# A change to a kernel

A Trainium2 kernel in raw Bass. Each change is traced through the code before it is run; then its result is given, and at the end why.

## The inputs

From the reference program:

~~~python
kernel_name = 'mk_macaron_d2_jaxref_r8_82a42d'
~~~

The reference program's inputs, by name, type and shape:

~~~text
L0_attn_x: float32 [8, 1024, 128]
L0_attn_Wq: float32 [128, 128]
L0_attn_Wk: float32 [128, 128]
L0_attn_Wv: float32 [128, 128]
L0_attn_Wo: float32 [128, 128]
L0_ffn_router_w: float32 [8, 128]
L0_ffn_lora_down: float32 [8, 16, 128]
L0_ffn_lora_up: float32 [8, 128, 16]
L1_attn_W_DQ: float32 [128, 32]
L1_attn_b_DQ: float32 [32]
L1_attn_W_UQ: float32 [32, 1024]
L1_attn_b_UQ: float32 [1024]
L1_attn_W_DKV: float32 [128, 32]
L1_attn_b_DKV: float32 [32]
L1_attn_W_UK: float32 [32, 1024]
L1_attn_b_UK: float32 [1024]
L1_attn_W_UV: float32 [32, 1024]
L1_attn_b_UV: float32 [1024]
L1_attn_W_QR: float32 [32, 256]
L1_attn_b_QR: float32 [256]
L1_attn_W_KR: float32 [128, 32]
L1_attn_b_KR: float32 [32]
L1_attn_W_O: float32 [1024, 128]
L1_attn_b_O: float32 [128]
L1_ffn_weight: float32 [128, 128]
L1_ffn_bias: float32 [128]
~~~

## The kernel

This version passes the check below. Parts that the changes do not touch are left out, as marked.

~~~python
import itertools
from contextlib import ExitStack
import numpy as np
import concourse.bass as bass
from concourse import mybir
F32 = mybir.dt.float32
F32R = mybir.dt.float32r
BF16 = mybir.dt.bfloat16
F8 = mybir.dt.float8e4
I32 = mybir.dt.int32
ALU = mybir.AluOpType
ACT = mybir.ActivationFunctionType
AX_X = mybir.AxisListType.X
P = 128
B, T, C = 8, 1024, 128
NT = T // P
HALF = T // 2
LN_EPS = 1e-5
E, R = 8, 16
W = 64
H0, D0 = 16, 8
NB = T // W
HB = NB // 2
REP = 4
# ... lines 25 to 31 stand in the diff
NQ = C // QB
FP6_UNIT = 2.0 ** 6
NH, DK, DC, DR = 8, 128, 32, 32
KR = DC + DR
QR = 3 * DC
QUARTER = T // 4
SCALE1 = 1.0 / float(np.sqrt(DK + DR))
class Count:
    def __init__(self, sem):
        self.sem, self.n, self.value = sem, 0, {}
    def up(self, key):
        self.n += 1
        self.value[key] = self.n
        return self.sem, 1
    def at(self, key):
        return self.sem, self.value.get(key, 1)
# ... lines 48 to 53 left out
class Engine:
    def __init__(self, engine):
        self.engine, self.seen = engine, {}
    def wait_ge(self, sem, value):
        if self.seen.get(sem.name, 0) < value:
            self.seen[sem.name] = value
            self.engine.wait_ge(sem, value)
# ... lines 61 to 73 left out
        self.tensor_reduce, self.scalar_tensor_tensor = engine.tensor_reduce, engine.scalar_tensor_tensor
        self.bn_stats, self.bn_aggr = engine.bn_stats, engine.bn_aggr
class GpSimdE(Engine):
    def __init__(self, engine):
        super().__init__(engine)
        self.tensor_copy, self.memset = engine.tensor_copy, engine.memset
        self.tensor_tensor, self.tensor_scalar = engine.tensor_tensor, engine.tensor_scalar
STAGES = "awbcmd"
def last_norm(stage, b):
    if b >= 2:
# ... lines 84 to 139 stand in the diff
Q_BUFS, P_BUFS = 3, 8
def low_rank_plan():
    U = B * NH
    PARTS = {"query": 3, "shift": 2, "o": 2, "turn": 2, "cq": 3, "key": 3, "const": 2, "value": 2,
             "back": 2, "proj": 2}
    had, banks = {}, itertools.cycle((6, 7))
    def begin(item):
        j = next(banks)
        before = had.get(j)
        had[j] = item
        return [item, j, before, 1]
    def prepare(b):
        return ([(kind, b, i) for kind in ("turn", "cq", "key") for i in range(2)]
                + [("const", b, 0), ("value", b, 0)])
    def regular(g):
        for kind, i, at in (("query", 0, -15), ("query", 1, -11), ("shift", 0, -6), ("shift", 1, -2), ("o", 0, 15)):
            u, rest = divmod(g - at, NT)
# ... lines 157 to 161 left out
    opening = []
    for item in [("bias", 0, 0)] + prepare(0):
        if item[0] == "bias":
            opening.append(((item, None, None), 1))
            continue
        run = begin(item)
        for part in range(1, PARTS[item[0]] + 1):
            opening.append((tuple(run[:3]), part))
    steps, running, waiting = [], [], []
    g = -PIPELINE
    while g < NT * U + 10 or running or waiting:
        early, late = [], []
        b, r = divmod(g, NT * NH)
        if 0 <= b < B - 1:
            if r < 8:
                early.append(((("norm", b + 1, r + 1), None, None), 1))
            elif r == 8:
                early.append(((("bias", b + 1, 0), None, None), 1))
                waiting += prepare(b + 1)
        if r == (9 if b < B else 7) and 1 <= b <= B:
            waiting += [("back", b - 1, i) for i in range(4)] + [("proj", b - 1, i) for i in range(2)]
        for run in running:
# ... lines 184 to 186 left out
        item = regular(g)
        if item is None and waiting and (g % NT in (0, 3, 4) or g >= NT * U):
            item = waiting.pop(0)
        if item:
            run = begin(item)
# ... lines 192 to 196 left out
def build_program(nc, x_in, w128, w_mla, w64, w33, w1, consts, spread_in, out):
    ctx = ExitStack()
    with ctx:
        def sb(name, shape, dt, where=ctx):
            return where.enter_context(nc.sbuf_tensor(name, shape, dt))
# ... lines 202 to 204 left out
        def signal(name):
            counts.append(Count(new_sem(name)))
            return counts[-1]
        pair = [ctx.enter_context(nc.psum_tensor(f"pair{i}", [P, 1024], F32)) for i in range(4)]
        def bank(j):
            return pair[j // 2][:, (j % 2) * 512:(j % 2) * 512 + 512]
        x = sb("x", [P, B * NT, C], F32)
        yT = sb("yT", [P, B, PADT], F32)
# ... lines 213 to 230 left out
        up_gated = sb("up_gated", [P, 2, C], F32)
        w_mix = sb("w_mix", [P, B, C], F32)
# ... lines 233 to 235 left out
        eye = cst[:, 0:P]
        mask_any, mask_first = cst[:, P:2 * P], cst[:, 2 * P:3 * P]
        o = 3 * P
        slots = cst[:, o:o + 1], cst[:, o + 1:o + 2]
# ... lines 240 to 242 left out
        at = [0]
# ... lines 244 to 248 left out
        lora_down = cut(C)
        lora_up = cut(C)
        w_qk = cut(P), cut(P)
        wv = cut(P)
        w_dq = cut(QR)
        w_keys = cut(P)
        b_keys = cut(1)
        w_ffn = cut(C)
        b_dq = Wt[0:QR, at[0]:at[0] + 1]
        wo0 = Wt64[:, :].rearrange("p (a n) -> p a n", a=2)
        w_qr = Wt33[:, :].rearrange("p (h i) -> p h i", h=NH)
        b_ffn, b_o, b_dkv = Wt1[:, 0:C], Wt1[:, C:2 * C], Wt1[:, 2 * C:2 * C + DC]
        win = ExitStack()
        queries = sb("queries", [P, 2, QUADS, HB, 2, W], F32R, win)
        keys = sb("keys", [P, 2, QUADS, PADT], F32R, win)
# ... lines 264 to 278 stand in the diff
        w_uq = cut(NH * (QR + 2), Wm).rearrange("p (h i) -> p h i", h=NH)
        w_uk = cut(NH * (DC + 1), Wm).rearrange("p (h i) -> p h i", h=NH)
        w_uv = cut(NH * (DC + 1), Wm).rearrange("p (h i) -> p h i", h=NH)
        w_o = cut(NH * C, Wm).rearrange("p (h i) -> p h i", h=NH)
        nb = NT * NQ
        def quantised_tiles(label):
            with ExitStack() as own:
                tq = sb(f"{label}_tq", [P, 2, nb, QB], F32, own)
                q8 = sb(f"{label}_q8", [P, 2, nb, QB], F8, own)
                scale, rscale = (sb(f"{label}_{n}", [P, 2, nb], F32, own) for n in ("scale", "rscale"))
                xd = sb(f"{label}_xd", [P, 2, nb, QB], F32, own)
                xdT = sb(f"{label}_xdT", [P, 2, T], F32, own)
                return tq, q8, scale, rscale, xd, xdT
# ... lines 292 to 299 left out
        w_out = sb("w_out", [P, 2, C], F32, low)
        bo_row = sb("bo_row", [1, C], F32, low)
        bo_all = sb("bo_all", [P, C], F32, low)
# ... lines 303 to 325 left out
        S_BANKS, T_BANK, O_BANK = (0, 1, 2, 3), 4, 5
# ... lines 327 to 336 left out
        x_dve, x_pool = signal("x_updated_by_dve"), signal("x_updated_by_pool")
        turned, featured = signal("features_turned"), signal("features_copied")
# ... lines 339 to 343 left out
        def y_ready(stage, b):
            return (y_act if stage in "cd" and b >= 2 or stage == "m" and b else y_dve).at((stage, b))
        def norm_stats(e, stage, b, first, last):
            k = b % 2
            if first == 0:
                e.wait_ge(*x_updated(stage, b))
                if last_norm(stage, b):
                    e.wait_ge(*y_ready(*last_norm(stage, b)))
            for t in range(first, last):
                ins = e.bn_stats(stats[:, k, t, :], x[:, b * NT + t, :])
            if last == NT:
                ins.then_inc(*stats_done.up((stage, b)))
# ... lines 356 to 371 left out
        def norm_scale(e, stage, b, first, last):
            k = b % 2
            if first == 0:
                e.wait_ge(*rstd_done.at((stage, b)))
                if y_free(stage, b):
                    e.wait_ge(*y_free(stage, b))
            for t in range(first, last):
                ins = e.tensor_scalar(y[:, k, t, :], x[:, b * NT + t, :], mv[:, k, t, 0:1],
                                      rstd[:, k, t:t + 1], ALU.subtract, ALU.mult)
            if last == NT:
                ins.then_inc(*y_dve.up((stage, b)))
        def norm_pool(e, stage, b, offset=False):
            k = b % 2
            e.wait_ge(*mv_done.at((stage, b)))
            e.tensor_scalar(veps[:, k, :], mv[:, k, :, 1], LN_EPS, None, ALU.add).then_inc(*mean_done.up((stage, b, 0)))
            e.wait_ge(*mean_done.at((stage, b, 0)))
            e.tensor_tensor(rstd[:, k, :], veps[:, k, :], halfneg[:, :], ALU.pow).then_inc(*rstd_done.up((stage, b)))
            if offset:
                e.tensor_scalar(mean_neg[:, k, :], mv[:, k, :, 0], -1.0, None, ALU.mult).then_inc(
                    *mean_done.up((stage, b, 1)))
                e.wait_ge(*mean_done.at((stage, b, 1)))
                e.wait_ge(*rstd_done.at((stage, b)))
                e.tensor_tensor(mean_neg[:, k, :], mean_neg[:, k, :], rstd[:, k, :], ALU.mult).then_inc(
                    *mean_done.up((stage, b, 2)))
        def norm_scale_act(e, stage, b, first, last):
# ... lines 397 to 400 left out
            for t in range(first, last):
                ins = e.activation(y[:, k, t, :], x[:, b * NT + t, :], ACT.Identity, bias=mean_neg[:, k, t:t + 1],
                                   scale=rstd[:, k, t:t + 1])
# ... lines 404 to 408 left out
        def pe_gated(e, L):
            if L == "b":
                e.wait_ge(*exps.at(2 * B * NB - 1))
                e.wait_ge(*x_dve.at(("w", B - 1)))
            else:
                e.wait_ge(*const_landed)
            for b in range(B):
                e.wait_ge(*y_ready(L, b))
                for half in range(2):
                    j = 2 * (b % 2) + half
                    if b >= 2:
                        e.wait_ge(*featured.at((L, b - 2, half)))
                    for t in range(NT // 2):
                        ins = e.transpose(bank(j)[:, t * P:(t + 1) * P], y[:, b % 2, half * (NT // 2) + t, :], eye)
                    ins.then_inc(*turned.up((L, b, half)))
            e.wait_ge(*weights_landed)
            e.wait_ge(*featured.at((L, B - 1, 1)))
# ... lines 426 to 436 left out
            for b in range(B):
                for half in range(2):
                    j = 6 + half
                    if b:
                        e.wait_ge(*x_dve.at((L, b - 1, half)))
# ... lines 442 to 446 left out
        def act_gated(e, L):
            for b in range(B):
                for half in range(2):
                    j = 2 * (b % 2) + half
                    e.wait_ge(*turned.at((L, b, half)))
                    e.activation(yT[:, b, W + half * HALF:W + (half + 1) * HALF], bank(j), ACT.Copy).then_inc(
                        *featured.up((L, b, half)))
            e.wait_ge(*gate_steps.at((L, "d")))
            e.activation(gate_buf[:, 10, 3:4], gate_buf[:, 10, 2:3], ACT.Exp).then_inc(*exp_done.up(L))
# ... lines 456 to 460 left out
        def dve_gated(e, L, n_early):
# ... lines 462 to 476 left out
            e.tensor_reduce(top[:, 0:1], logit, AX_X, ALU.max).then_inc(*gate_steps.up((L, "top")))
            e.wait_ge(*gate_steps.at((L, "top")))
            e.scalar_tensor_tensor(out=eq1, in0=logit, scalar=top[:, 0:1], in1=expert_rank,
                                   op0=ALU.is_equal, op1=ALU.mult).then_inc(*gate_steps.up((L, "eq1")))
            e.wait_ge(*gate_steps.at((L, "eq1")))
            e.tensor_reduce(wm1, eq1, AX_X, ALU.max).then_inc(*gate_steps.up((L, "wm1")))
# ... lines 483 to 485 left out
            e.scalar_tensor_tensor(out=rest, in0=sel1, scalar=-3.0e38, in1=logit, op0=ALU.mult,
                                   op1=ALU.add).then_inc(*gate_steps.up((L, "rest")))
            e.wait_ge(*gate_steps.at((L, "rest")))
            e.tensor_reduce(top2[:, 0:1], rest, AX_X, ALU.max).then_inc(*gate_steps.up((L, "top2")))
            e.wait_ge(*gate_steps.at((L, "top2")))
            e.tensor_tensor(d_, top2[:, 0:1], top[:, 0:1], ALU.subtract).then_inc(*gate_steps.up((L, "d")))
            e.scalar_tensor_tensor(out=eq2, in0=rest, scalar=top2[:, 0:1], in1=expert_rank,
                                   op0=ALU.is_equal, op1=ALU.mult).then_inc(*gate_steps.up((L, "eq2")))
            e.wait_ge(*gate_steps.at((L, "eq2")))
            e.tensor_reduce(wm2, eq2, AX_X, ALU.max).then_inc(*gate_steps.up((L, "wm2")))
# ... lines 496 to 498 left out
            e.tensor_scalar(den, e_, 1.0, None, ALU.add).then_inc(*gate_steps.up((L, "den")))
# ... lines 500 to 502 left out
            e.tensor_tensor(g2, g1, e_, ALU.mult).then_inc(*gate_steps.up((L, "g2")))
            e.tensor_scalar(ga, sel1, g1, None, ALU.mult).then_inc(*gate_steps.up((L, "ga")))
            e.wait_ge(*gate_steps.at((L, "ga")))
            e.scalar_tensor_tensor(out=gb, in0=sel2, scalar=g2, in1=ga, op0=ALU.mult,
                                   op1=ALU.add).then_inc(*gate_steps.up((L, "gb")))
# ... lines 508 to 513 left out
            for b in range(B):
                if b >= 2:
                    e.wait_ge(*mixed.at((L, b - 2)))
                e.tensor_scalar(up_gated[:, b % 2, :], lora_up, gate_col[:, b:b + 1], None,
                                ALU.mult).then_inc(*up_done.up((L, b)))
            e.wait_ge(*mixed.at((L, B - 1)))
            for j in range(2):
                e.tensor_tensor(w_mix[:, 4 * j:4 * j + 4, :], bank(4 + j).rearrange("p (b c) -> p b c", b=4),
                                eye.unsqueeze(1).broadcast_to([P, 4, C]), ALU.add).then_inc(*mix_done.up((L, j)))
            for b in range(B):
                e.wait_ge(*x_updated(L, b))
                for half in range(2):
                    e.wait_ge(*mix_used.at((L, b, half)))
                    xs = x[:, b * NT + half * (NT // 2):b * NT + (half + 1) * (NT // 2), :]
                    ins = e.scalar_tensor_tensor(out=xs, in0=bank(6 + half).rearrange("p (t c) -> p t c", c=C),
                                                 scalar=0.5, in1=xs, op0=ALU.mult, op1=ALU.add)
                    ins.then_inc(*x_dve.up((L, b, half)))
                x_dve.value[L, b] = x_dve.n
                if b == 2:
                    for n in range(n_early):
                        norm_begin_dve(e, after, n)
                if b in (3, 4) and b - 3 < n_early:
                    norm_scale(e, after, b - 3, 0, NT)
        opening_w, plan_w = window_plan()
        part_pe, part_act = signal("window_part_by_pe"), signal("window_part_by_act")
        part_dve, part_pool = signal("window_part_by_dve"), signal("window_part_by_pool")
        spread_done = signal("spread_rounded")
        scored, negated = signal("window_scores"), signal("window_maxima_negated")
# ... lines 542 to 547 stand in the diff
                return
# ... lines 549 to 583 stand in the diff
                for s in range(2):
# ... lines 585 to 715 stand in the diff
            k0 = W * (half * HB + m)
            banks = [S_BANKS[(2 * n + r) % 4] for r in range(2)]
            if n >= 2:
                e.wait_ge(*exps.at(2 * n - 3))
            if m == 0:
                e.wait_ge(*(part_pool if hb else part_act).at(("q", hb, QUADS - 1)))
                e.wait_ge(*part_act.at(("k", hb, QUADS - 1)))
            for r in range(2):
                rows = slice(64 * r, 64 * r + 64)
                mask = mask_bf[rows, 1 if half == m == 0 else 0, :].unsqueeze(1).broadcast_to([W, QUADS, P])
                e.matmul(bank(banks[r]).rearrange("p (q k) -> p q k", q=QUADS), both_rows[rows, :], mask, start=True,
                         stop=False, skip_group_check=True)
            for q in range(QUADS):
                for r in range(2):
                    rows = slice(64 * r, 64 * r + 64)
                    ins = e.matmul(bank(banks[r])[:, q * P:(q + 1) * P],
                                   queries[rows, hb % 2, q, m].rearrange("p s w -> p (s w)"),
                                   keys[rows, b % 2, q, k0:k0 + 2 * W], start=False, stop=True,
                                   skip_group_check=True)
# ... lines 735 to 829 stand in the diff
        xd_turned, xd_copied, products = signal("dequantised_turned"), signal("dequantised_copied"), signal("products")
        amax_bank = bank(7)
        def dve_scale(e, key, src, amax, scale, rscale):
            e.tensor_reduce(amax, src, AX_X, ALU.max, apply_absolute_value=True).then_inc(*q_steps.up((key, "amax")))
            e.wait_ge(*q_steps.at((key, "amax")))
            e.tensor_scalar(scale, amax, FP6_UNIT / 7.5, FP6_UNIT * 1e-30, ALU.mult, ALU.max).then_inc(
                *q_steps.up((key, "scale")))
            e.wait_ge(*q_steps.at((key, "scale")))
            e.reciprocal(rscale, scale).then_inc(*q_steps.up((key, "recip")))
        def pool_scale(e, key, src, n_rows, rscale, tq):
            e.wait_ge(*q_steps.at((key, "recip")))
            e.tensor_tensor(tq, src, rscale.unsqueeze(2).broadcast_to([P, n_rows, QB]), ALU.mult).then_inc(
                *scaled.up(key))
        def act_round(e, key, tq, q8):
            e.wait_ge(*scaled.at(key))
            e.activation(q8, tq, ACT.Identity, bias=below_tie, saturate=False).then_inc(*rounded.up(key))
        def pool_dequantise(e, key, q8, scale, dst, n_rows):
            e.wait_ge(*rounded.at(key))
            e.tensor_tensor(dst, q8, scale.unsqueeze(2).broadcast_to([P, n_rows, QB]), ALU.mult).then_inc(
                *dequant.up(key))
        def dve_quantised(e, L):
            tq, q8, scale, rscale, xd, xdT = quant[L]
            def scale_batch(b):
                k = b % 2
                e.wait_ge(*y_ready(L, b))
                if b >= 2:
                    e.wait_ge(*dequant.at((L, b - 2)))
                dve_scale(e, (L, b), y[:, k].rearrange("p t (b k) -> p (t b) k", k=QB),
                          amax_bank[:, k * nb:(k + 1) * nb], scale[:, k], rscale[:, k])
# ... lines 859 to 866 left out
            for i in range(B + 1):
# ... lines 868 to 875 left out
                if i:
                    b = i - 1
                    e.wait_ge(*x_updated(L, b))
                    for half in range(2):
                        n = b * NT + half * (NT // 2)
                        xs = x[:, n:n + NT // 2, :]
                        e.wait_ge(*products.at((L, b, half)))
                        e.scalar_tensor_tensor(out=xs, in0=bank(4 + (2 * b + half) % 3).rearrange(
                            "p (t c) -> p t c", c=C), scalar=0.5, in1=xs, op0=ALU.mult, op1=ALU.add).then_inc(
                            *x_dve.up((L, b, half)))
                    x_dve.value[L, b] = x_dve.n
        def pool_quantised(e, L):
            tq, q8, scale, rscale, xd, xdT = quant[L]
# ... lines 889 to 910 left out
        def act_quantised(e, L):
            tq, q8, scale, rscale, xd, xdT = quant[L]
# ... lines 913 to 919 left out
            if L == "c":
                act_round(e, "w", tq[:, 1, 0:NQ, :], q8[:, 1, 0:NQ, :])
                e.wait_ge(*xd_turned.at("w"))
                e.activation(wdT, bank(4)[:, 0:P], ACT.Copy).then_inc(*xd_copied.up("w"))
            for b in range(B):
# ... lines 925 to 929 left out
                for half in range(2):
                    e.wait_ge(*xd_turned.at((L, b, half)))
                    e.activation(xdT[:, k, half * HALF:(half + 1) * HALF], bank(2 * k + half), ACT.Copy).then_inc(
# ... lines 933 to 935 left out
        def pe_quantised(e, L):
            xd, xdT = quant[L][4:]
            if L == "c":
                e.wait_ge(*x_dve.at(("b", B - 1)))
                e.wait_ge(*dequant.at("w"))
                e.transpose(bank(4)[:, 0:P], up_gated[:, 0, :], eye).then_inc(*xd_turned.up("w"))
                e.wait_ge(*xd_copied.at("w"))
            else:
                e.wait_ge(*x_dve.at(("m", B - 1)))
            for b in range(B):
# ... lines 946 to 955 left out
                for half in range(2):
                    n = 2 * b + half
                    j = 4 + n % 3
                    if n >= 3:
                        e.wait_ge(*x_dve.at((L, *divmod(n - 3, 2))))
# ... lines 961 to 985 left out
        def low_bank_free(e, before):
# ... lines 987 to 996 left out
            elif kind == "turn":
                e.wait_ge(*featured.at(("m", a, i)))
# ... lines 999 to 1008 left out
            else:
                e.wait_ge(*x_dve.at(("m", a, i)))
        def pe_low_part(e, item, j, before, part):
# ... lines 1012 to 1045 left out
            elif kind == "turn":
                e.wait_ge(*y_ready("m", a))
                for t in range(NT // 2):
                    ins = e.transpose(bank(j)[:, t * P:(t + 1) * P], y[:, a % 2, i * (NT // 2) + t, :], eye)
                ins.then_inc(*turned.up(("m", a, i)))
            elif kind == "cq":
                e.wait_ge(*featured.at(("m", a, 1)))
# ... lines 1053 to 1074 left out
        def act_low_part(e, item, j, before, part):
            kind, a, i = item
            sl = slice(i * HALF, (i + 1) * HALF)
            if kind == "query" and part == 2:
                e.wait_ge(*query_done.at((a, i)))
                queries_free(e, a)
                e.activation(q_hi[:, a % Q_BUFS, sl], bank(j), ACT.Copy).then_inc(*q_hi_done.up((a, i)))
# ... lines 1082 to 1110 left out
        def dve_low_part(e, item, j, before, part):
# ... lines 1112 to 1137 left out
            elif kind == "proj" and part == 2:
                xs = x[:, a * NT + 4 * i:a * NT + 4 * i + 4, :]
# ... lines 1140 to 1168 left out
        def pool_low_part(e, item, j, before, part):
# ... lines 1170 to 1172 left out
            elif kind == "bias":
                xs = x[:, a * NT:(a + 1) * NT, :]
# ... lines 1175 to 1326 left out
            e.tensor_copy(eye_r[:, :], eye).then_inc(*set_low.up("eye"))
# ... lines 1328 to 1450 left out
        def _(eng):
            sync(eng)
        @block.tensor
        def _(eng):
            pe(TensorE(eng))
        @block.vector
        def _(eng):
            dve(VectorE(eng))
        @block.scalar
        def _(eng):
            act(ScalarE(eng))
        @block.gpsimd
        def _(eng):
# ... lines 1464 to 1479 left out
    kind = np.arange(4)[None, :, None, None]
# ... lines 1481 to 1483 left out
    part = np.where(kind < 2, product // 2, product % 2)
    take = (feature == (4 * quad + head) * D0 + d) & (part == kind % 2)
    return take.astype(np.float32).reshape(C, 4 * QUADS * P)
def kernel(**inputs):
# ... lines 1488 to 1491 left out
        return np.concatenate(parts, axis=-1)
    def by_head(m, n):
        return m.reshape(m.shape[0], NH, n).transpose(2, 1, 0)
    wv = w["L0_attn_Wv"].T.reshape(C, QUADS, 2, 2 * D0).transpose(0, 2, 1, 3).reshape(C, C)
# ... lines 1496 to 1522 left out
~~~

## The check

Each version is built for the chip and then run in the instruction-level simulator with its race detector on. The run must end, and the outputs must be finite and agree with the reference within bounds. A version can fail by a data race, a semaphore race, a deadlock, NaN or inf, wrong values, a read of memory that it has not written, or a refusal by the build. The simulator fills memory that was never written with NaN and refuses most reads of bytes that still belong to an earlier tile.

## Change 1, to the kernel above

~~~diff
--- before.py
+++ after.py
@@ -25,7 +25,7 @@
 QUADS = H0 // 4
 G = H0 // 2
 VW = 2 * D0 + 1
-P_TURNED = 6
+P_TURNED = 8
 SCALE0 = float(D0) ** -0.5
 PADT = W + T
 QB = 32
@@ -84,56 +84,50 @@
         return stage, b - 2
     i = STAGES.index(stage)
     return (STAGES[i - 1], B - 2 + b) if i else None
+PAIRS = B * NB
 def window_plan():
-    PARTS = {"turn": 3, "once": 3, "q": 2, "k": 2, "v": 2, "back": 2, "out": 4}
-    had = {}
-    def start(item, j):
+    had, begun = {}, {}
+    def place(item, j, n):
         before = had.get(j)
-        had[j] = item
-        return [item, j, before, 0]
-    def part_of(run):
-        run[3] += 1
-        return tuple(run[:3]), run[3]
+        had[j], begun[item] = item, n
+        return item, j, before
     def projections(hb):
         return ([("once", hb, w) for w in range(2)]
-                + [(kind, hb, q) for q in range(QUADS) for kind in ("q", "k")]
-                + [("v", hb, i) for i in range(2)])
-    opening = []
-    for n, item in enumerate([("turn", 0, 0)] + projections(0)):
-        run = start(item, (6, 7)[(n - 1) % 2 if n else 0])
-        opening += [part_of(run) for _ in range(PARTS[item[0]])]
-    units = 2 * B * NB
-    waiting, outs, active, norm, steps = [], [], {}, None, []
-    for i in range(units + 24):
-        now = {"norm": None, "parts": []}
-        if i % (2 * HB) == 0:
-            hb = i // (2 * HB)
-            if hb % 2 == 0 and hb // 2 + 1 < B:
-                norm = [hb // 2 + 1, 0]
-            if hb + 1 < 2 * B:
-                waiting += projections(hb + 1)
-        if norm:
-            norm[1] += 1
-            now["norm"] = tuple(norm)
-            if norm[1] == 8:
-                waiting.append(("turn", norm[0], 0))
-                norm = None
+                + [(kind, hb, i) for kind in ("q", "k") for i in range(QUADS)])
+    def fits(item, j, n):
+        kind, hb, _ = item
+        if kind in ("once", "proj") and j == 7:
+            return False
+        if kind == "v" and n < HB * (hb - 1) + 3:
+            return False
+        needs = {"once": ("turn", hb // 2, 1), "q": ("once", hb, 0), "k": ("once", hb, 1)}.get(kind)
+        return needs is None or begun.get(needs, n) < n
+    opening = [place(item, 6 + n % 2, -1) for n, item in enumerate(
+        [("turn", 0, 0), ("turn", 0, 1)] + projections(0) + [("v", 0, 0), ("v", 0, 1)])]
+    outs, first, last, steps = [], [], [], []
+    for n in range(PAIRS + 7):
+        hb, m = divmod(n, HB)
+        if m == 0 and hb + 1 < 2 * B:
+            first += projections(hb + 1)
+            last += [("v", hb + 1, i) for i in range(2)]
+        if n % (2 * HB) == HB - 1 and hb // 2 + 1 < B:
+            first += [("turn", hb // 2 + 1, half) for half in range(2)]
+        if n % 4 == 0 and 0 <= n - 8 < PAIRS:
+            outs.append(("out", n // 4 - 2, 0))
+        if n % 8 == 5 and 0 <= n - 13 < PAIRS:
+            outs.append(("proj", n // 8 - 1, 0))
+        slots = []
         for j in (6, 7):
-            if j in active:
-                now["parts"].append(part_of(active[j]))
-                kind, a, _ = active[j][0]
-                if active[j][3] == PARTS[kind]:
-                    del active[j]
-                    if kind == "back" and a % 2 == 1:
-                        outs.append(("out", a // 2, 0))
-        for j in (6, 7):
-            if j not in active and (outs or waiting) and (i % 2 == j % 2 or len(active) == 0):
-                active[j] = start((outs or waiting).pop(0), j)
-                now["parts"].append(part_of(active[j]))
-        if i % 4 == 2 and 0 <= i - 10 < units:
-            outs.append(("back", (i - 10) // 4, 0))
-        steps.append(now)
-    assert not (waiting or outs or active)
+            for queue in (outs, first, last):
+                item = next((item for item in queue if fits(item, j, n)), None)
+                if item:
+                    queue.remove(item)
+                    slots.append(place(item, j, n))
+                    break
+            else:
+                slots.append(None)
+        steps.append(slots)
+    assert not (outs or first or last)
     return opening, steps
 ROW_LEAD = 13
 PIPELINE = 15
@@ -264,15 +258,16 @@
         vals = sb("vals", [P, 2, HB, G, VW], F32, win)
         o_n = w_mix[:, 4:8, :].rearrange("p b c -> p (b c)").rearrange(
             "p (k m g d) -> p k m g d", k=2, m=4, g=G)
-        q_parts = sb("q_parts", [P, 2, HALF], F32, win)
         once = sb("once", [P, 2, 2, HALF], F32R, win)
         spread = sb("spread", [P, 4, QUADS, P], F32R, win)
         prob = sb("prob", [P, 4, QUADS, P], F32, win)
-        pT = sb("pT", [P, P_TURNED, QUADS, P], F32, win)
+        turned_keep = yT[:, 2:8, :].rearrange("p b c -> p (b c)")
+        pT = turned_keep[:, 0:P_TURNED * QUADS * P].rearrange("p (k q m) -> p k q m", k=P_TURNED, q=QUADS)
+        q_parts = turned_keep[:, P_TURNED * QUADS * P:][:, 0:QUADS * HALF].rearrange("p (i c) -> p i c", i=QUADS)
         o_turned_w = w_mix[:, 0:4, :]
-        mx_neg = sb("mx_neg", [P, 2, QUADS], F32, win)
+        mx_neg = sb("mx_neg", [P, 4, QUADS], F32, win)
         rsum = sb("rsum", [P, 2, 4, QUADS], F32, win)
-        oT = sb("oT", [G * D0, 2, 4, W], F32, win)
+        oT = sb("oT", [G * D0, 2, 2, 4, W], F32, win)
         win.close()
         Wm = sb("Wm", list(w_mla.shape), F32)
         at[0] = 0
@@ -542,6 +537,7 @@
         exps, p_turned = signal("window_exponentials"), signal("window_probabilities_turned")
         p_taken, weighed = signal("window_turned_copied"), signal("window_weighed")
         o_taken, inverted, divided = signal("window_weighed_copied"), signal("window_inverse"), signal("window_divided")
+        o_back = signal("window_weighed_turned_back")
         units = 2 * B * NB
         def window_bank_free(e, before):
             if before is None:
@@ -549,35 +545,27 @@
             kind, a, i = before
             if kind == "once":
                 e.wait_ge(*part_dve.at(before))
-            elif kind == "out":
+            elif kind == "proj":
                 e.wait_ge(*x_dve.at(("w out", a)))
             elif kind == "turn":
-                e.wait_ge(*featured.at(("w", a, 1)))
-            elif kind == "back":
-                e.wait_ge(*divided.at(a))
+                e.wait_ge(*featured.at(("w", a, i)))
             else:
                 e.wait_ge(*part_act.at(before))
-        def pe_window_part(e, item, j, before, part):
+        def pe_window_part(e, item, j, before):
             kind, hb, i = item
             b, half = divmod(hb, 2)
-            if kind == "turn" and part <= 2:
-                b, half = hb, part - 1
-                if half == 0:
-                    window_bank_free(e, before)
-                    e.wait_ge(*y_ready("w", b))
-                else:
-                    e.wait_ge(*featured.at(("w", b, 0)))
+            window_bank_free(e, before)
+            if kind == "turn":
+                e.wait_ge(*y_ready("w", hb))
                 for t in range(NT // 2):
-                    ins = e.transpose(bank(j)[:, t * P:(t + 1) * P], y[:, b % 2, half * (NT // 2) + t, :], eye)
-                ins.then_inc(*turned.up(("w", b, half)))
-            elif kind == "once" and part == 1:
-                window_bank_free(e, before)
+                    ins = e.transpose(bank(j)[:, t * P:(t + 1) * P], y[:, hb % 2, i * (NT // 2) + t, :], eye)
+                ins.then_inc(*turned.up(("w", hb, i)))
+            elif kind == "once":
                 e.wait_ge(*featured.at(("w", b, 1)))
-                e.matmul(bank(j), w_qk[i], yT[:, b, W + half * HALF:W + (half + 1) * HALF], start=True,
+                e.matmul(bank(j), w_qk[i], yT[:, b % 2, W + half * HALF:W + (half + 1) * HALF], start=True,
                          stop=True, skip_group_check=True).then_inc(*part_pe.up(item))
-            elif kind in ("q", "k") and part == 1:
+            elif kind in ("q", "k"):
                 which = 0 if kind == "q" else 1
-                window_bank_free(e, before)
                 if hb == i == 0:
                     e.wait_ge(*spread_done.at(0))
                 e.wait_ge(*part_dve.at(("once", hb, which)))
@@ -585,131 +573,138 @@
                     ins = e.matmul(bank(j), spread[:, 2 * which + s, i, :], once[:, which, s, :], start=s == 0,
                                    stop=s == 1, skip_group_check=True)
                 ins.then_inc(*part_pe.up(item))
-            elif kind == "v" and part == 1:
-                window_bank_free(e, before)
+            elif kind == "v":
                 for m in range(4):
                     n = half * HB + 4 * i + m
-                    ins = e.matmul(bank(j)[:, m * P:(m + 1) * P], yT[:, b, W * n:W * n + 2 * W], wv, start=True,
+                    ins = e.matmul(bank(j)[:, m * P:(m + 1) * P], yT[:, b % 2, W * n:W * n + 2 * W], wv, start=True,
                                    stop=True, skip_group_check=True)
                 ins.then_inc(*part_pe.up(item))
-            elif kind == "back" and part == 1:
-                window_bank_free(e, before)
-                e.wait_ge(*o_taken.at(hb))
-                for t in range(4):
-                    ins = e.transpose(bank(j)[:, t * P:(t + 1) * P], o_turned_w[:, t, :], eye)
-                ins.then_inc(*part_pe.up(item))
-            elif kind == "out" and part == 1:
-                window_bank_free(e, before)
+            elif kind == "out":
                 e.wait_ge(*divided.at(2 * hb + 1))
                 for m in range(4):
                     ins = e.transpose(bank(j)[0:G * D0, m * P:(m + 1) * P],
                                       o_n[:, hb % 2, m].rearrange("p g d -> p (g d)"), eye)
-                ins.then_inc(*part_pe.up((*item, 1)))
-            elif kind == "out" and part == 3:
-                e.wait_ge(*part_act.at(item))
-                for n in range(2):
+                ins.then_inc(*part_pe.up(item))
+            else:
+                e.wait_ge(*part_act.at(("out", 2 * hb + 1, 0)))
+                for n in range(4):
                     for a in range(2):
                         ins = e.matmul(bank(j)[:, n * C:(n + 1) * C],
-                                       oT[:, a, 2 * n:2 * n + 2, :].rearrange("p m w -> p (m w)"),
+                                       oT[:, n // 2, a, n % 2 * 2:n % 2 * 2 + 2, :].rearrange("p m w -> p (m w)"),
                                        wo0[:, a, :], start=a == 0, stop=a == 1, skip_group_check=True)
-                ins.then_inc(*part_pe.up((*item, 3)))
-        def act_window_part(e, item, j, before, part):
+                ins.then_inc(*part_pe.up(item))
+        def act_window_part(e, item, j):
             kind, hb, i = item
             b, half = divmod(hb, 2)
-            if kind == "turn" and part >= 2:
-                b, half = hb, part - 2
-                e.wait_ge(*turned.at(("w", b, half)))
-                e.activation(yT[:, b, W + half * HALF:W + (half + 1) * HALF], bank(j), ACT.Copy).then_inc(
-                    *featured.up(("w", b, half)))
-            elif kind == "once" and part == 2:
-                e.wait_ge(*part_pe.at(item))
+            if kind == "turn":
+                e.wait_ge(*turned.at(("w", hb, i)))
+                e.activation(yT[:, hb % 2, W + i * HALF:W + (i + 1) * HALF], bank(j), ACT.Copy).then_inc(
+                    *featured.up(("w", hb, i)))
+                return
+            e.wait_ge(*part_pe.at(item))
+            if kind == "once":
+                if hb:
+                    e.wait_ge(*part_pe.at(("q" if i == 0 else "k", hb - 1, QUADS - 1)))
                 e.activation(once[:, i, 0, :], bank(j), ACT.Copy, scale=(SCALE0, 1.0)[i]).then_inc(*part_act.up(item))
-            elif kind == "q" and part == 2:
-                e.wait_ge(*part_pe.at(item))
-                if hb == 0:
-                    for s in range(2):
-                        ins = e.activation(queries[:, 0, i, :, s, :], bank(j).rearrange("p (n w) -> p n w", w=W),
-                                           ACT.Copy, scale=slots[s])
-                    ins.then_inc(*part_act.up(item))
-                    return
-                if (hb, i) >= (1, 2):
-                    e.wait_ge(*part_pool.at(("q", hb, i - 2) if i >= 2 else ("q", hb - 1, i + 2)))
-                e.activation(q_parts[:, i % 2, :], bank(j), ACT.Copy).then_inc(*part_act.up(item))
-            elif kind == "k" and part == 2:
-                e.wait_ge(*part_pe.at(item))
+            elif kind == "q" and hb == 0:
+                for s in range(2):
+                    ins = e.activation(queries[:, 0, i, :, s, :], bank(j).rearrange("p (n w) -> p n w", w=W),
+                                       ACT.Copy, scale=slots[s])
+                ins.then_inc(*part_act.up(item))
+            elif kind == "q":
+                if hb >= 2:
+                    e.wait_ge(*part_pool.at(("q", hb - 1, i)))
+                e.activation(q_parts[:, i, :], bank(j), ACT.Copy).then_inc(*part_act.up(item))
+            elif kind == "k":
                 if b >= 2:
                     e.wait_ge(*scored.at(2 * HB * (2 * (b - 2) + 2) - 1))
                 e.activation(keys[:, b % 2, i, W + half * HALF:W + (half + 1) * HALF], bank(j),
                              ACT.Copy).then_inc(*part_act.up(item))
-            elif kind == "v" and part == 2:
-                e.wait_ge(*part_pe.at(item))
+            elif kind == "v":
                 if hb >= 2:
                     e.wait_ge(*weighed.at(2 * HB * (hb - 1) // 4 - 1))
                 whole = bank(j).rearrange("p (n g v) -> p n g v", n=4, g=G)
                 e.activation(vals[:, hb % 2, 4 * i:4 * i + 4, :, 0:2 * D0], whole, ACT.Copy).then_inc(
                     *part_act.up(item))
-            elif kind == "out" and part == 2:
-                e.wait_ge(*part_pe.at((*item, 1)))
-                if hb:
-                    e.wait_ge(*part_pe.at(("out", hb - 1, 0, 3)))
-                e.activation(oT[:, :].rearrange("p a m w -> p m a w"),
+            elif kind == "out":
+                if hb >= 2:
+                    e.wait_ge(*part_pe.at(("proj", hb // 2 - 1, 0)))
+                e.activation(oT[:, hb % 2].rearrange("p a m w -> p m a w"),
                              bank(j)[0:G * D0, :].rearrange("p (m a w) -> p m a w", m=4, a=2),
                              ACT.Copy).then_inc(*part_act.up(item))
-        def dve_window_part(e, item, j, before, part):
+        def dve_window_part(e, item, j):
             kind, hb, i = item
-            if kind == "once" and part == 3:
+            if kind == "once":
                 e.wait_ge(*part_act.at(item))
                 e.scalar_tensor_tensor(out=once[:, i, 1, :], in0=bank(j), scalar=(SCALE0, 1.0)[i],
                                        in1=once[:, i, 0, :], op0=ALU.mult, op1=ALU.subtract).then_inc(
                     *part_dve.up(item))
-            elif kind == "back" and part == 2:
-                dve_divide(e, hb, j, item)
-            elif kind == "out" and part == 4:
-                b = hb // 4
-                e.wait_ge(*part_pe.at((*item, 3)))
+            elif kind == "proj":
+                b = hb // 2
+                e.wait_ge(*part_pe.at(item))
                 e.wait_ge(*x_dve.at(("a", b)))
-                xs = x[:, 2 * hb:2 * hb + 2, :]
-                e.tensor_tensor(xs, bank(j)[:, 0:2 * C].rearrange("p (t c) -> p t c", t=2), xs,
-                                ALU.add).then_inc(*x_dve.up(("w out", hb)))
-                if hb % 4 == 3:
+                xs = x[:, 4 * hb:4 * hb + 4, :]
+                e.tensor_tensor(xs, bank(j).rearrange("p (t c) -> p t c", t=4), xs, ALU.add).then_inc(
+                    *x_dve.up(("w out", hb)))
+                if hb % 2 == 1:
                     x_dve.value["w", b] = x_dve.n
+        def pool_window_part(e, item):
+            kind, hb, i = item
+            e.wait_ge(*part_act.at(item))
+            if hb >= 2:
+                e.wait_ge(*scored.at(2 * HB * (hb - 1) - 1))
+            for s in range(2):
+                ins = e.tensor_scalar(queries[:, hb % 2, i, :, s, :],
+                                      q_parts[:, i, :].rearrange("p (n w) -> p n w", w=W), slots[s], None, ALU.mult)
+            ins.then_inc(*part_pool.up(item))
         def pe_window(e):
             e.wait_ge(*x_dve.at(("a", B - 1)))
-            for (item, j, before), part in opening_w:
-                pe_window_part(e, item, j, before, part)
+            for item, j, before in opening_w:
+                pe_window_part(e, item, j, before)
             e.wait_ge(*set_dve.at("mask"))
             e.wait_ge(*set_pool.at("window"))
-            for i, step in enumerate(plan_w):
-                if i % 2 == 0 and i < units:
-                    pe_window_scores(e, i // 2)
-                if 0 <= i - 3 < units:
-                    u = i - 3
-                    e.wait_ge(*exps.at(u))
-                    if u:
-                        e.wait_ge(*p_taken.at(u - 1))
-                    for q in range(QUADS):
-                        ins = e.transpose(bank(T_BANK)[:, q * P:(q + 1) * P], prob[:, u % 4, q, :], eye)
-                    ins.then_inc(*p_turned.up(u))
-                if i % 4 == 1 and 0 <= i - 9 < units:
-                    pe_window_weigh(e, (i - 9) // 4)
-                for (item, j, before), part in step["parts"]:
-                    pe_window_part(e, item, j, before, part)
+            for n, items in enumerate(plan_w):
+                if n < PAIRS:
+                    pe_window_scores(e, n)
+                if 0 <= 2 * n - 3 < units:
+                    pe_window_turn(e, 2 * n - 3)
+                if n % 2 == 0 and 0 <= n - 4 < PAIRS:
+                    pe_window_weigh(e, n // 2 - 2)
+                if n % 2 == 1 and 0 <= n - 5 < PAIRS:
+                    pe_window_back(e, n // 2 - 2)
+                for slot in items:
+                    if slot:
+                        pe_window_part(e, *slot)
+                if 0 <= 2 * n - 2 < units:
+                    pe_window_turn(e, 2 * n - 2)
+        def pe_window_turn(e, u):
+            e.wait_ge(*exps.at(u))
+            if u:
+                e.wait_ge(*p_taken.at(u - 1))
+            for q in range(QUADS):
+                ins = e.transpose(bank(T_BANK)[:, q * P:(q + 1) * P], prob[:, u % 4, q, :], eye)
+            ins.then_inc(*p_turned.up(u))
         def pe_window_weigh(e, k):
             if k:
-                e.wait_ge(*o_taken.at(k - 1))
+                e.wait_ge(*divided.at(k - 1))
             else:
                 e.wait_ge(*set_dve.at("o bank"))
             e.wait_ge(*p_taken.at(4 * k + 3))
             for u in range(4 * k, 4 * k + 4):
                 n, r = divmod(u, 2)
                 hb, m = divmod(n, HB)
-                if m == r == 0:
-                    e.wait_ge(*part_act.at(("v", hb, 1)))
+                if m % 4 == r == 0:
+                    e.wait_ge(*part_act.at(("v", hb, m // 4)))
                 for q in range(QUADS):
                     ins = e.matmul(bank(O_BANK)[q * DC:q * DC + VW, (u % 4) * P:(u % 4 + 1) * P],
                                    vals[:, hb % 2, m, r * QUADS + q, :], pT[:, u % P_TURNED, q, :], start=True,
                                    stop=True, skip_group_check=True)
             ins.then_inc(*weighed.up(k))
+        def pe_window_back(e, k):
+            e.wait_ge(*o_taken.at(k))
+            for t in range(4):
+                ins = e.transpose(bank(O_BANK)[:, t * P:(t + 1) * P], o_turned_w[:, t, :], eye)
+            ins.then_inc(*o_back.up(k))
         def pe_window_scores(e, n):
             hb, m = divmod(n, HB)
             b, half = divmod(hb, 2)
@@ -735,95 +730,97 @@
                     if q == QUADS - 1:
                         ins.then_inc(*scored.up(2 * n + r))
         def act_window(e):
-            for (item, j, before), part in opening_w:
-                act_window_part(e, item, j, before, part)
-            for i, step in enumerate(plan_w):
-                if 0 <= i - 2 < units:
-                    u = i - 2
-                    e.wait_ge(*negated.at(u))
-                    if u >= 4:
-                        e.wait_ge(*p_turned.at(u - 4))
-                    for q in range(QUADS):
-                        ins = e.activation(prob[:, u % 4, q, :], bank(S_BANKS[u % 4])[:, q * P:(q + 1) * P], ACT.Exp,
-                                           bias=mx_neg[:, u % 2, q:q + 1])
-                    ins.then_inc(*exps.up(u))
-                for (item, j, before), part in step["parts"]:
-                    act_window_part(e, item, j, before, part)
-                if i % 4 == 2 and 0 <= i - 10 < units:
-                    k = (i - 10) // 4
-                    e.wait_ge(*weighed.at(k))
-                    if k:
-                        e.wait_ge(*part_pe.at(("back", k - 1, 0)))
-                    e.activation(o_turned_w.rearrange("p t c -> p (t c)"), bank(O_BANK), ACT.Copy).then_inc(
-                        *o_taken.up(k))
+            for item, j, before in opening_w:
+                act_window_part(e, item, j)
+            for n, items in enumerate(plan_w):
+                for r in range(2):
+                    if n < PAIRS:
+                        act_window_exponentials(e, 2 * n + r)
+                    if r == 1 and n % 2 == 0 and 0 <= n - 4 < PAIRS:
+                        k = n // 2 - 2
+                        e.wait_ge(*weighed.at(k))
+                        if k:
+                            e.wait_ge(*o_back.at(k - 1))
+                        e.activation(o_turned_w.rearrange("p t c -> p (t c)"), bank(O_BANK), ACT.Copy).then_inc(
+                            *o_taken.up(k))
+                    if items[r]:
+                        item, j, before = items[r]
+                        act_window_part(e, item, j)
+        def act_window_exponentials(e, u):
+            e.wait_ge(*negated.at(u))
+            if u >= 4:
+                e.wait_ge(*p_turned.at(u - 4))
+            for q in range(QUADS):
+                ins = e.activation(prob[:, u % 4, q, :], bank(S_BANKS[u % 4])[:, q * P:(q + 1) * P], ACT.Exp,
+                                   bias=mx_neg[:, u % 4, q:q + 1])
+            ins.then_inc(*exps.up(u))
         def dve_window(e):
             e.memset(bank(O_BANK), 0.0).then_inc(*set_dve.up("o bank"))
             e.wait_ge(*spread_landed)
             e.tensor_copy(spread[:, :, :, :], prob[:, :, :, :]).then_inc(*spread_done.up(0))
-            for (item, j, before), part in opening_w:
-                dve_window_part(e, item, j, before, part)
-            for i, step in enumerate(plan_w):
-                if 0 <= i - 4 < units:
-                    u = i - 4
-                    e.wait_ge(*p_turned.at(u))
-                    if u >= P_TURNED:
-                        e.wait_ge(*weighed.at((u - P_TURNED) // 4))
-                    e.tensor_copy(pT[:, u % P_TURNED].rearrange("p q k -> p (q k)"), bank(T_BANK)).then_inc(
-                        *p_taken.up(u))
-                if 0 <= i - 1 < units:
-                    u = i - 1
-                    e.wait_ge(*scored.at(u))
-                    if u >= 2:
-                        e.wait_ge(*exps.at(u - 2))
-                    e.tensor_reduce(mx_neg[:, u % 2, :], bank(S_BANKS[u % 4]).rearrange("p (q k) -> p q k", q=QUADS),
-                                    AX_X, ALU.max, negate=True).then_inc(*negated.up(u))
-                if step["norm"]:
-                    b, part = step["norm"]
-                    if part in (1, 2):
-                        norm_stats(e, "w", b, 4 * (part - 1), 4 * part)
-                    elif part == 3:
+            for item, j, before in opening_w:
+                dve_window_part(e, item, j)
+            for n, items in enumerate(plan_w):
+                if n and plan_w[n - 1][0]:
+                    item, j, before = plan_w[n - 1][0]
+                    dve_window_part(e, item, j)
+                if n < PAIRS:
+                    dve_window_max(e, 2 * n)
+                if 0 <= 2 * n - 3 < units:
+                    dve_window_take(e, 2 * n - 3)
+                if n < PAIRS:
+                    dve_window_max(e, 2 * n + 1)
+                if 0 <= 2 * n - 2 < units:
+                    dve_window_take(e, 2 * n - 2)
+                if n % 2 == 1 and 0 <= n - 5 < PAIRS:
+                    dve_divide(e, n // 2 - 2)
+                b, r = n // (2 * HB) + 1, n % (2 * HB)
+                if b < B:
+                    if r < 3:
+                        norm_stats(e, "w", b, 3 * r, min(3 * r + 3, NT))
+                    elif r == 3:
                         norm_aggregate(e, "w", b)
-                    elif part in (7, 8):
-                        norm_scale(e, "w", b, 4 * (part - 7), 4 * (part - 6))
-                for (item, j, before), part in step["parts"]:
-                    dve_window_part(e, item, j, before, part)
-                if i == units + 2:
+                    elif r in (5, 6):
+                        norm_scale(e, "w", b, 4 * (r - 5), 4 * (r - 4))
+                if n == PAIRS:
                     norm_begin_dve(e, "b", 0)
-                if i == units + 5:
+                if n == PAIRS + 3:
                     norm_scale(e, "b", 0, 0, NT)
-        def dve_divide(e, k, j, item):
-            whole = bank(j).rearrange("p (u q v) -> p u q v", u=4, q=QUADS)
+        def dve_window_take(e, u):
+            e.wait_ge(*p_turned.at(u))
+            if u >= P_TURNED:
+                e.wait_ge(*weighed.at((u - P_TURNED) // 4))
+            e.tensor_copy(pT[:, u % P_TURNED].rearrange("p q k -> p (q k)"), bank(T_BANK)).then_inc(*p_taken.up(u))
+        def dve_window_max(e, u):
+            e.wait_ge(*scored.at(u))
+            if u >= 4:
+                e.wait_ge(*exps.at(u - 4))
+            e.tensor_reduce(mx_neg[:, u % 4, :], bank(S_BANKS[u % 4]).rearrange("p (q k) -> p q k", q=QUADS),
+                            AX_X, ALU.max, negate=True).then_inc(*negated.up(u))
+        def dve_divide(e, k):
+            whole = bank(O_BANK).rearrange("p (u q v) -> p u q v", u=4, q=QUADS)
             into = o_n[:, k // 2 % 2, k % 2 * 2:k % 2 * 2 + 2].rearrange("p m (r q) d -> p (m r) q d", r=2)
-            e.wait_ge(*part_pe.at(item))
+            e.wait_ge(*o_back.at(k))
             if k >= 2:
                 e.wait_ge(*divided.at(k - 2))
             e.reciprocal(rsum[:, k % 2], whole[:, :, :, VW - 1]).then_inc(*inverted.up(k))
             e.wait_ge(*inverted.at(k))
             if k >= 4:
-                e.wait_ge(*part_pe.at(("out", k // 2 - 2, 0, 1)))
+                e.wait_ge(*part_pe.at(("out", k // 2 - 2, 0)))
             for a in range(2):
                 rows = slice(64 * a, 64 * a + 64)
                 ins = e.tensor_tensor(into[rows], whole[rows, :, :, a * D0:(a + 1) * D0],
                                       rsum[rows, k % 2].unsqueeze(3).broadcast_to([W, 4, QUADS, D0]), ALU.mult)
             ins.then_inc(*divided.up(k))
-        def pool_window_part(e, item):
-            kind, hb, i = item
-            e.wait_ge(*part_act.at(item))
-            if hb >= 2:
-                e.wait_ge(*scored.at(2 * HB * (hb - 1) - 1))
-            for s in range(2):
-                ins = e.tensor_scalar(queries[:, hb % 2, i, :, s, :],
-                                      q_parts[:, i % 2, :].rearrange("p (n w) -> p n w", w=W), slots[s], None,
-                                      ALU.mult)
-            ins.then_inc(*part_pool.up(item))
         def pool_window(e):
-            for i, step in enumerate(plan_w):
-                if step["norm"] and step["norm"][1] == 3:
-                    norm_pool(e, "w", step["norm"][0])
-                for (item, j, before), part in step["parts"]:
-                    if item[0] == "q" and item[1] and part == 2:
-                        pool_window_part(e, item)
-                if i == units + 2:
+            for n, items in enumerate(plan_w):
+                for slot in items:
+                    if slot and slot[0][0] == "q":
+                        pool_window_part(e, slot[0])
+                b, r = n // (2 * HB) + 1, n % (2 * HB)
+                if b < B and r == 3:
+                    norm_pool(e, "w", b)
+                if n == PAIRS:
                     norm_pool(e, "b", 0)
         q_steps, scaled = signal("quantise_steps"), signal("quantise_scaled")
         rounded, dequant = signal("quantise_rounded"), signal("dequantised")
~~~

### Trace

1. The diff, in order.
 - `P_TURNED` goes from 6 to 8.
 - `window_plan` is rewritten: one list of two slots (banks 6, 7) per pair of units, with `PAIRS + 7` = 135 steps.
 - `pT` and `q_parts` become views of `yT[:, 2:8, :]`. `mx_neg` grows to 4 slots and `oT` gains a slot axis.
 - New semaphore `o_back`.
 - The part functions lose `part`. "back" moves to `O_BANK`, and "out" splits into "out" and "proj". `yT` is indexed `b % 2`.
 - The PE, ACT, DVE and Pool window loops are re-sequenced.

2. Views. `yT[:, 2:8, :]` has 6 × 1088 = 6528 fp32 per partition. `pT` takes 8 × 4 × 128 = 4096 and `q_parts` takes 4 × 512 = 2048, for 6144 in all. They are disjoint and in bounds. SBUF use shrinks: two tiles go, and `oT` adds 2 KiB.

3. Plan, first trips (HB = 8).
 - n=0: bank 6 once0(hb 1), bank 7 empty, since "q" needs `begun < n`.
 - n=1: once1, q0. n=2: q1, q2. n=3: q3, k0. n=4: k1, k2. n=5: k3, v0. n=6: v1. n=7: turn(1,0), turn(1,1).
 - n=8: out0. n=9: once0(hb 2). n=10: once1, q0. n=11: q1, q2. n=12: out1, q3. n=13: proj0, k0. n=14: k1, k2. n=15: k3, v(2,0).
 All of hb 2's q and k are issued before its scores at n=16.

4. Plan, middle trip.
 - n=16: out2, v(2,1). n=17: once0(3). n=18: once1, q0. n=19: q1, q2. n=20: out3, q3. n=21: proj1, k0. n=22: k1, k2. n=23: k3, turn(2,0).
 - n=24: out4, turn(2,1). n=25: once0(4), v(3,0). n=26 to 30: once1 to k2, with out5 and proj2. n=31: k3, v(3,1). n=32: out6, v(4,0). n=33: once0(5), v(4,1).
 - By n=40 the queue repeats with period 16.
 The tightest "v" here is v(3,1) at n=31. Pair 28 is weighed at k=14, n=2k+4=32, and `part_act.at(("v", hb, m // 4))` guards it. It is one step early.

5. Plan, end. out31 goes out at n=132, proj15 at n=133, and the last v(15,1) near n=120. DVE handles `plan_w[n - 1][0]`, so proj15 is handled at n=134, the last step. "once" and "proj" refuse bank 7, so reading only slot 0 on DVE loses nothing. The final assert holds.

6. Does `yT[:, b % 2]` get overwritten while still read? turn(3) writes slot 1 from n=39, and the last reader of batch 1 is v(3,1) at n=31. Both are on PE, and ACT's copy waits `turned`, raised by a later PE instruction. The Trainium skill's TensorE page says matmuls complete in program order, so the earlier reads are over. "v" has no own `featured` wait, but once(hb) always precedes it on PE (25 before 32) and waits `featured` half 1. Column reads reach W*15+128 = 1088, the row's end, and the pad of slots 0 and 1 is outside the views. The pad's zeroing is in omitted lines; `v(0)` read that pad in the opening of the old plan too, at the same position relative to the setup waits.

7. Can the views collide with stage a or b users of `yT`? The first `q_parts` write is ACT at n=1, after `negated.at(0)`, which DVE raises after finishing stage a. It also follows PE, which waited `x_dve.at(("a", B - 1))`. The first `pT` write follows `p_turned.at(0)` from PE. At the far end ACT rewrites `yT` only after `turned` for b, behind every weigh on PE. Pool's reads of `q_parts` are covered because PE waited `part_pool` for hb 15. Closed on the printed lines.

8. `pT` reuse: take u waits `weighed.at((u - 8) // 4)`. u=8 is taken at n=5 and weigh 0 is issued at n=4. u=12 is taken at n=7 and weigh 1 is at n=6. No circle forms. `q_parts[:, i]` waits `part_pool` of (hb−1, i) from hb=2, and hb 1 is the first writer.

9. `O_BANK` now has four users. weigh k (n=2k+4) waits `divided.at(k-1)`; ACT copies after `weighed`; back k (n=2k+5) waits `o_taken`; divide k waits `o_back`. Each access is chained, so no bank collision. weigh fills 17 rows of each 32, so do the other rows turn into garbage? They hold zeros from the memset, then finite transposed values from back. After the transpose they land in columns 17..31 of each group of 32, and `dve_divide` reads only 0..16. ACT rewrites `o_turned_w` after `o_back.at(k-1)`. Harmless.

10. Deadlock at step n. PE runs scores n (needs exps 2n−3, ACT n−1), then turn 2n−3 (needs take 2n−4, DVE n−1), then weigh, back and items, then turn 2n−2. Items need `part_dve` of once(n−1), which DVE serves at the top of step n without needing PE step n. turn 2n−2 needs take 2n−3, which sits behind max 2n and that needs only scores n. ACT's item between the exponentials needs PE items, which need nothing from ACT's second exponential. out hb (n=4hb+8) needs divide 2hb+1 at n=4hb+7. Every edge points backwards.

11. `mx_neg` slot u%4 waits exps u−4, and `prob` waits `p_turned` u−4. `oT[:, hb % 2]` is written for out2 (n=16) after proj0 (n=13). proj0 reads both slots after `part_act` of out1. The output tile 4hb+n matches windows 8hb+2n, so x rows agree, and `x_dve.value["w", b]` is set on odd hb. ACT's visit to a "proj" only waits.

12. Norms. Batch n//16+1: stats at r=0..2 cover 3+3+2 tiles, aggregate at 3, Pool at 3, scale at 5 and 6, so y is ready before turn at r=7 of the same group. Pool's q item at that step needs only ACT's step-n copy. `y_free` is in omitted lines, but the `turned` keys ("w", b, half) it could use are still raised.

13. Each semaphore still has one incrementing engine: `o_back` on PE, `part_pool` on Pool. Pool touches only SBUF, as the Trainium skill's PSUM page requires. Stage b's banks follow `exps`, `x_dve` for w, and PE's own wait for v(15,1) in bank 7.

14. Forecast: no fault on the printed lines. The riskiest access is the `pT` and `q_parts` storage inside `yT`, closed by the `b % 2` indexing and by PE order behind `turned`. A pass is expected, with some doubt left to the omitted setup lines.

Verdict before the run: it passes the check (chance of passing: 85 in 100).

### Result

The version passed the check. It also gave the right result on a Trainium2 chip.

## Why change 1 passed

A near version deadlocked:

~~~text
DeadlockException: Deadlock detected!
simulate(): machine quiescent with 22 timeline(s) still parked — deadlock:
  Core 0: ACT waits for PE, PE waits for ACT.
  Core 0: ACT is stuck at I-22910 (Activation, kernel.py:625): window_weighed (Sem143) is 3 and must be >= 4. PE I-692 (Matmult, kernel.py:697) would add 1, but comes 38 instructions after I-650, where PE is stuck; 60 more instructions would add to it.
  Core 0: PE is stuck at I-650 (Matmult, kernel.py:577): window_part_by_act (Sem134) is 25 and must be >= 26. ACT I-22910 (Activation, kernel.py:625) would add 1, but ACT is stuck at it; 198 more instructions would add to it.
[cut]
~~~

From that version to this one:

~~~diff
--- before.py
+++ after.py
@@ -98,4 +98,6 @@
         kind, hb, _ = item
         if kind in ("once", "proj") and j == 7:
+            return False
+        if kind == "v" and n < HB * (hb - 1) + 3:
             return False
         needs = {"once": ("turn", hb // 2, 1), "q": ("once", hb, 0), "k": ("once", hb, 1)}.get(kind)
~~~

It could most easily have broken at an early "v" item. For `hb >= 2` ACT copies it only after `e.wait_ge(*weighed.at(2 * HB * (hb - 1) // 4 - 1))`, that is k = 4(hb-1)-1, which PE issues at n = 2k+4 = HB*(hb-1)+2. `fits` refuses "v" while `n < HB * (hb - 1) + 3`, so PE has issued that weigh in the step before at the latest.

The near version lacks those two lines. Replaying its plan by hand, v(2,0) goes to bank 7 at n=8 beside out0 in bank 6, and v(2,1) to bank 7 at n=9. ACT then waits at v(2,0) for `window_weighed` 4, which is k=3, issued at n=10. PE at v(2,1) waits through `window_bank_free` for v(2,0)'s copy.

The counts agree: the opening raises `part_act` 12 times, hb 1 adds 12, out0 makes 25, and v(2,0) would be 26, the value on which PE is stuck. The I-650 to v(2,1) match is read from these counts. With the rule, v(2,0) lands at n=15.

The rule that decides: a wait in one engine's stream must not need an instruction that its producer issues only after waiting for something at or behind that wait in the same stream. The code and the message give it.

The trace in hindsight. No step tested the wait that decided the near version. Step 3 and step 4 replay the guarded plan correctly, but step 3 explains the empty bank 7 at n=0 by "q" alone, where the guard is what refuses v(1,0), and step 4 checks "v" only for being late. Step 10 clears deadlock without naming ACT's `weighed` wait.

Step 10, "needs exps 2n−3, ACT n−1": unit 2n−3 is 2(n−2)+1, so ACT step n−2. Step 10, "that needs only scores n": `dve_window_max` also waits `exps.at(u - 4)`, unit 2n−4, again ACT step n−2, so the edge still points backwards. Step 12, "needs only ACT's step-n copy": for `hb >= 2` `pool_window_part` also waits `scored.at(2 * HB * (hb - 1) - 1)`, at n=19 unit 31 of pair 15, already scored.

Steps 6 and 12 rested on left-out lines for the pad and `y_free`; the simulator and chip runs settle those for this version.

To carry over. When a plan moves work items between in-order engine streams, check each item's earliest step as well as its latest: compare the step at which its copy waits for a buffer's last reader with the step at which the producer issues that reader.
